# A change to a kernel

A Trainium2 kernel in Tile for eight cores. Each change is traced through the code before it is run; then its result is given, and at the end why.

## The inputs

From the reference program:

~~~python
kernel_name = 'mk_flamingo_gated_d1_seqx_r4_9703c6'
~~~

The reference program's inputs, by name, type and shape, before any split over the cores:

~~~text
x: bfloat16 [8, 256, 512]
ctx_2048: bfloat16 [8, 256, 512]
g_xattn: bfloat16 [1]
g_ffn: bfloat16 [1]
L0_xattn_ssm_kernel: bfloat16 [32, 512]
L0_xattn_D: bfloat16 [32]
L0_ffn_W1: bfloat16 [6, 2048, 512]
L0_ffn_B1: bfloat16 [6, 2048]
L0_ffn_W2: bfloat16 [6, 512, 2048]
L0_ffn_B2: bfloat16 [6, 512]
L0_ffn_LN_G: bfloat16 [5, 512]
L0_ffn_LN_B: bfloat16 [5, 512]
~~~

## The kernel

This version passes the check below.

~~~python
from concourse import mybir
import concourse.bass as bass
from concourse.ap import AP
from concourse.masks import make_identity
BF = mybir.dt.bfloat16
F32 = mybir.dt.float32
I32 = mybir.dt.int32
ALU = mybir.AluOpType
ACT = mybir.ActivationFunctionType
ALLC = ("core_a", "core_b", "hbm")
GROUPS = [list(range(8))]
NB = 6
EPS = 1e-5
MAGIC = float(0x5F3759DF)
def input_shard_spec():
    return {
        "x": (None, ALLC, None),
        "ctx_2048": (None, ALLC, None),
        "L0_xattn_ssm_kernel": (ALLC, None),
        "L0_xattn_D": (ALLC,),
        "L0_ffn_W1": (None, "hbm", ("core_a", "core_b")),
        "L0_ffn_W2": (None, None, ALLC),
    }
def view(ap, dims, offset=0):
    return AP(tensor=ap.tensor, offset=ap.offset + offset, ap=[list(ap.ap[0])] + [list(d) for d in dims])
def kernel(tc, ins, outs):
    nc = tc.nc
    W1, W2 = ins["L0_ffn_W1"], ins["L0_ffn_W2"]
    ssm = ins["L0_xattn_ssm_kernel"]
    out = outs[0]
    def rsqrt_steps(pool, v, shape, tag, dt=F32):
        y = pool.tile(shape, F32, name="nw_y" + tag)
        a = pool.tile(shape, F32, name="nw_a" + tag)
        h = pool.tile(shape, F32, name="nw_h" + tag)
        p = pool.tile(shape, F32, name="nw_p" + tag)
        r = pool.tile(shape, dt, name="nw_r" + tag)
        c = 0.375 ** 0.5
        V = nc.vector
        return r, [
            lambda: V.tensor_scalar(y[:].bitcast(I32), v.bitcast(I32), -0.5, MAGIC, ALU.mult, ALU.add),
            lambda: V.tensor_tensor(a[:], y[:], y[:], ALU.mult),
            lambda: V.scalar_tensor_tensor(h[:], a[:], c, v, ALU.mult, ALU.mult),
            lambda: V.scalar_tensor_tensor(p[:], h[:], -10.0 / 3.0 * c, h[:], ALU.add, ALU.mult),
            lambda: V.scalar_tensor_tensor(r[:], p[:], 1.875, y[:], ALU.add, ALU.mult),
        ]
    PE, ACTE, DVE, SP = mybir.EngineType.PE, mybir.EngineType.Activation, mybir.EngineType.DVE, mybir.EngineType.SP
    with (
        tc.sbuf_pool(name="const", bufs=1) as cp,
        tc.sbuf_pool(name="wb", bufs=3) as wb,
        tc.sbuf_pool(name="stage", bufs=2) as sp,
        tc.sbuf_pool(name="act", bufs=2) as ap_,
        tc.sbuf_pool(name="small", bufs=1) as sm,
        tc.psum_pool(name="psa", bufs=4) as psa,
        tc.psum_pool(name="psb", bufs=3) as psb,
        tc.psum_pool(name="pss", bufs=1) as pss,
        tc.tile_pool(name="dram", bufs=1, space=bass.MemoryType.DRAM) as dp,
        tc.manual_schedule(engines={PE, ACTE, DVE, SP}),
    ):
        nc.scalar.preload_act_table(ACT.Gelu)
        xr = cp.tile([128, 2, 512], BF, name="xr")
        cr = cp.tile([128, 2, 512], BF, name="cr")
        xf = ins["x"][:, :, :].rearrange("b r l -> (b r) l")
        cf = ins["ctx_2048"][:, :, :].rearrange("b r l -> (b r) l")
        s4 = cp.tile([4, 640], BF, name="s4")
        d4 = cp.tile([4, 1], BF, name="d4")
        T = cp.tile([128, 4, 512], BF, name="T")
        s_ = ssm[:, :]
        gg = cp.tile([128, 2], BF, name="gg")
        nc.sync.dma_start(out=cr[:], in_=cf.rearrange("(t p) l -> p t l", p=128))
        nc.scalar.dma_start(out=xr[:], in_=xf.rearrange("(t p) l -> p t l", p=128))
        nc.sync.dma_start(out=s4[:, 128:640], in_=ssm[:, :])
        nc.scalar.dma_start(out=d4[:], in_=ins["L0_xattn_D"][:].rearrange("(p o) -> p o", o=1))
        nc.sync.dma_start(out=T[:, :, 128:512], in_=AP(tensor=s_.tensor, offset=s_.offset + 1, ap=[[1, 128], [512, 4], [1, 384]]))
        for i, nm in enumerate(("g_xattn", "g_ffn")):
            g_ = ins[nm][:]
            nc.scalar.dma_start(out=gg[:, i:i + 1], in_=AP(tensor=g_.tensor, offset=g_.offset, ap=[[0, 128], [1, 1]]))
        w1n, w2n = {}, {}
        def load_w1(blk):
            w1n[blk] = sp.tile([128, 8, 128], BF, name="w1n")
            nc.sync.dma_start(out=w1n[blk][:].rearrange("p q d -> p (q d)"), in_=W1[blk].rearrange("(p q) d -> p (q d)", p=128))
        def load_w2(blk):
            w2n[blk] = sp.tile([128, 4, 256], BF, name="w2n")
            nc.sync.dma_start(out=w2n[blk][:].rearrange("p q h -> p (q h)"), in_=W2[blk].rearrange("(p q) h -> p q h", p=128))
        def load_w(blk):
            load_w1(blk)
            load_w2(blk)
        load_w1(0)
        nc.vector.memset(s4[:, 0:128], 0.0)
        ident = cp.tile([128, 128], BF, name="ident")
        make_identity(nc, ident[:])
        onesm = cp.tile([128, 128], BF, name="onesm")
        nc.vector.memset(onesm[:], 1.0 / 512.0)
        junk = pss.tile([128, 2, 128], F32, name="st")
        def warm(n):
            for _ in range(n):
                nc.tensor.matmul(junk[:, 0], lhsT=onesm[:], rhs=onesm[:], start=True, stop=True)
        warm(24)
        perm = cp.tile([128, 4, 12, 4], BF, name="perm")
        idv = ident[:].rearrange("p (b h r) -> p h r b", b=4, h=4)
        for h in range(4):
            nc.vector.tensor_copy(perm[:, h, 0:8], idv[:, h])
        nc.vector.tensor_copy(perm[:, :, 8:12].rearrange("p h r b -> p h (r b)"), perm[:, :, 0:4].rearrange("p h r b -> p h (r b)"))
        w1b, w2b = {}, {}
        def gather(dst, parts):
            with tc.collective(replica_groups=GROUPS, shared_outs=[dst[:]], sems=1) as cc:
                (recv,) = cc.sems
                inc = 0
                for d, s, rep, kw in parts:
                    inc += cc.remote_dma_broadcast_einops(d, s, remote_sem=recv, repeat=rep, **kw)
                cc.wait_inc(recv, inc, acquire=[dst[:]])
        def prep(blk, which):
            if which == 1:
                t = sp.tile([128, 4, 32, 8], BF, name="w1t")
                src = t[:].rearrange("p a j q -> p a (j q)")
                def step(i):
                    nc.vector.transpose(t[:, 2 * i:2 * i + 2].rearrange("p a j q -> p q a j"),
                                        w1n[blk][:].rearrange("p q (a i) -> p q a i", a=4)[:, :, 2 * i:2 * i + 2])
            else:
                t = sp.tile([128, 4, 2, 32, 4], BF, name="w2t")
                src = t[:].rearrange("p a e j q -> p a (e j q)")
                def step(i):
                    nc.vector.transpose(t[:, :, i].rearrange("p a j q -> p q a j"),
                                        w2n[blk][:].rearrange("p q (e a i) -> p e q a i", e=2, a=4)[:, i])
            return src, step
        def send(blk, which, src):
            w = (w1b, w2b)[which - 1]
            buf = w[blk] = wb.tile([128, 8, 4, 256], BF, name="wbuf")
            gather(buf, [(buf[32 * a:32 * a + 32], src[:, a, :], "R (b i) x -> S i R b x", dict(sizes=dict(b=4))) for a in range(4)])
        def send_first(which, t):
            w = (w1b, w2b)[which - 1]
            buf = w[0] = wb.tile([128, 8, 4, 256], BF, name="wbuf")
            gather(buf, [(buf[:].rearrange("p r b x -> p r (b x)"), t, "R p f -> S p R f", {})])
        crev = cp.tile([128, 2, 512], BF, name="crev")
        for t in range(2):
            nc.vector.tensor_copy(crev[:, t], cr[:, t, ::-1])
        nc.vector.tensor_tensor(s4[:, 128:129], s4[:, 128:129], d4[:], ALU.add)
        for h in range(4):
            sv = s4[h:h + 1, :]
            nc.sync.dma_start(out=T[:, h, 0:128], in_=AP(tensor=sv.tensor, offset=sv.offset + 1, ap=[list(sv.ap[0]), [1, 128], [1, 128]]))
        cx = [cp.tile([128, 4, 4, 48], BF, name="cx%d" % t) for t in range(2)]
        qx = [cp.tile([128, 4, 4, 48], BF, name="qx%d" % t) for t in range(2)]
        def to_feature(src, dst, t, rev, dve=True):
            for l2 in range(2):
                ps = psa.tile([128, 2, 192], F32, name="pa")
                for i in range(2):
                    lb = 2 * l2 + i
                    s = (3 - lb) if rev else lb
                    nc.tensor.matmul(ps[:, i], lhsT=src[:, t, 128 * s:128 * s + 128], rhs=perm[:].rearrange("p h r b -> p (h r b)"),
                                     start=(i == 0), stop=True, skip_group_check=True)
                o = dst[t][:, 2 * l2:2 * l2 + 2].rearrange("p l h c -> p l (h c)")
                if l2 == 0 and dve:
                    nc.vector.tensor_copy(o, ps[:])
                else:
                    nc.scalar.copy(o, ps[:])
        kv = {}
        def make_kv(eng, t, mb):
            if mb == 0:
                kv[t] = ap_.tile([128, 4, 4, 160], BF, name="kv", bufs=2)
            c0 = cx[t][:, mb, :, 0:32]
            eng.tensor_tensor(
                view(kv[t][:, mb], [[160, 4], [32, 5], [1, 32]]),
                view(c0, [[48, 4], [0, 5], [1, 32]]),
                view(c0, [[48, 4], [4, 5], [1, 32]]), ALU.mult)
        load_w2(0)
        to_feature(crev, cx, 0, True)
        to_feature(crev, cx, 1, True, dve=False)
        warm(6)
        psw = psb.tile([128, 8, 128], BF, name="pb")
        for q_ in range(8):
            nc.tensor.transpose(psw[:, q_], w1n[0][:, q_], ident[:])
        w1x = sp.tile([128, 4, 32, 8], BF, name="w1t")
        nc.scalar.copy(w1x[:], psw[:].rearrange("p q (b j) -> p b j q", b=4))
        send_first(1, w1x[:].rearrange("p b j q -> p (b j q)"))
        tg = cp.tile([128, 2], F32, name="tg")
        nc.scalar.activation(tg[:], gg[:], ACT.Tanh)
        q = cp.tile([128, 2, 512], BF, name="q")
        def q_tasks(t):
            st_ = sm.tile([128, 6], F32, name="bst%d" % t)
            mv = sm.tile([128, 2], F32, name="mv%d" % t)
            ve = sm.tile([128, 1], F32, name="ve%d" % t)
            rsg = sm.tile([128, 1], F32, name="rsg%d" % t)
            r, steps = rsqrt_steps(sm, ve[:], [128, 1], "q%d" % t)
            return [
                lambda: nc.vector.bn_stats(st_[:], xr[:, t]),
                lambda: nc.vector.bn_aggr(mv[:], st_[:]),
                lambda: nc.vector.tensor_scalar(ve[:], mv[:, 1:2], EPS, None, ALU.add),
            ] + steps + [
                lambda: nc.vector.tensor_tensor(rsg[:], r[:], tg[:, 0:1], ALU.mult),
                lambda: nc.vector.tensor_scalar(q[:, t], xr[:, t], mv[:, 0:1], rsg[:], ALU.subtract, ALU.mult),
            ]
        Q = q_tasks(0)
        Q[0]()
        for mb in range(4):
            make_kv(nc.vector, 0, mb)
            Q[mb + 1]()
        for f in Q[5:]:
            f()
        Q = q_tasks(1)
        for mb in range(4):
            make_kv(nc.gpsimd, 1, mb)
        def w2_first():
            w2x = sp.tile([128, 4, 2, 32, 4], BF, name="w2t")
            psw = psb.tile([128, 2, 4, 128], BF, name="pb")
            for e in range(2):
                for q_ in range(4):
                    nc.tensor.transpose(psw[:, e, q_], w2n[0][:, q_, 128 * e:128 * e + 128], ident[:])
                nc.scalar.copy(w2x[:, :, e], psw[:, e].rearrange("p q (k j) -> p k j q", k=4))
            send_first(2, w2x[:].rearrange("p k e j q -> p (k e j q)"))
        b1n = cp.tile([96, 128], BF, name="b1n")
        nc.sync.dma_start(out=b1n[:], in_=ins["L0_ffn_B1"][:, :].rearrange("b (g c) -> (b g) c", c=128))
        pn = cp.tile([64, 128], BF, name="pn")
        nc.sync.dma_start(out=pn[0:24], in_=ins["L0_ffn_B2"][:, :].rearrange("b (k c) -> (b k) c", c=128))
        nc.sync.dma_start(out=pn[24:44], in_=ins["L0_ffn_LN_G"][:, :].rearrange("b (k c) -> (b k) c", c=128))
        nc.sync.dma_start(out=pn[44:64], in_=ins["L0_ffn_LN_B"][:, :].rearrange("b (k c) -> (b k) c", c=128))
        load_w(1)
        b2row = cp.tile([128, 512], BF, name="b2row")
        bl = ins["L0_ffn_B2"][5:6, :]
        nc.sync.dma_start(out=b2row[:], in_=AP(tensor=bl.tensor, offset=bl.offset, ap=[[0, 128], [1, 512]]))
        def ln_state(half):
            return sm.tile([128, 2, 4, 128], BF, name="zq%d" % half)
        def ln_tasks(half, zq, blk, res):
            o = {}
            def sums():
                a = sm.tile([128, 2, 2, 128], BF, name="zs%d" % half)
                nc.vector.tensor_tensor(a[:], zq[:, :, 0:2], zq[:, :, 2:4], ALU.add)
                o["s"] = sm.tile([128, 2, 128], BF, name="zt%d" % half)
                nc.vector.tensor_tensor(o["s"][:], a[:, :, 0], a[:, :, 1], ALU.add)
            def stat():
                o["st"] = pss.tile([128, 2, 128], F32, name="st")
                nc.tensor.matmul(o["st"][:].rearrange("p a b -> p (a b)"), lhsT=onesm[:], rhs=o["s"][:].rearrange("p a b -> p (a b)"), start=True, stop=True)
            def msq():
                o["m2"] = sm.tile([128, 128], F32, name="m2%d" % half)
                nc.scalar.activation(o["m2"][:], o["st"][:, 0], ACT.Square)
            def cent():
                o["t"] = sm.tile([128, 4, 128], BF, name="lt%d" % half)
                nc.vector.tensor_tensor(o["t"][:], zq[:, 0], o["st"][:, 0].unsqueeze(1).broadcast_to([128, 4, 128]), ALU.subtract)
            def rsq():
                v = sm.tile([128, 128], F32, name="lv%d" % half)
                nc.vector.scalar_tensor_tensor(v[:], o["st"][:, 1], EPS, o["m2"][:], ALU.add, ALU.subtract)
                o["r"], steps = rsqrt_steps(sm, v[:], [128, 128], "l%d" % half, BF)
                for f in steps:
                    f()
            def norm():
                o["x"] = ap_.tile([128, 4, 128], BF, name="xh%d" % half)
                nc.vector.tensor_tensor(o["x"][:], o["t"][:], o["r"][:].unsqueeze(1).broadcast_to([128, 4, 128]), ALU.mult)
                if blk is None:
                    res[half] = o["x"]
                else:
                    res[half] = ap_.tile([128, 4, 128], BF, name="xo%d" % half)
            def aff():
                if blk is None:
                    return
                for k in range(4):
                    gc = PT[:, 24 + blk * 4 + k:25 + blk * 4 + k]
                    bc = PT[:, 44 + blk * 4 + k:45 + blk * 4 + k]
                    if k % 2 == 0:
                        nc.vector.tensor_scalar(res[half][:, k], o["x"][:, k], gc, bc, ALU.mult, ALU.add)
                    else:
                        nc.scalar.activation(res[half][:, k], o["x"][:, k], ACT.Identity, bias=bc, scale=gc)
            return dict(sums=sums, stat=stat, msq=msq, cent=cent, rsq=rsq, norm=norm, aff=aff)
        ys, att, x1, xcur, x1tok, pr = {}, {}, {}, {}, {}, {}
        first = {}
        def conv(t, lb):
            ys[t, lb] = ap_.tile([128, 4, 160], BF, name="ys", bufs=6)
            for h2 in range(2):
                y = psa.tile([128, 2, 160], F32, name="pa")
                for i in range(2):
                    for mb in range(lb + 1):
                        u = lb - mb
                        nc.tensor.matmul(y[:, i], lhsT=T[:, 2 * h2 + i, 128 * u:128 * u + 128], rhs=kv[t][:, mb, 2 * h2 + i, :],
                                         start=(i == 0 and mb == 0), stop=(mb == lb), skip_group_check=True)
                nc.scalar.copy(ys[t, lb][:, 2 * h2:2 * h2 + 2], y[:])
        def prods(t, lb):
            p = pr[t, lb] = ap_.tile([128, 4, 256], BF, name="pr", bufs=3)
            y = ys[t, lb]
            qa = qx[t][:, lb, :, 0:32]
            nc.vector.tensor_tensor(view(p[:], [[256, 4], [32, 5], [1, 32]]), view(y[:], [[160, 4], [32, 5], [1, 32]]),
                                    view(qa, [[48, 4], [0, 5], [1, 32]]), ALU.mult)
            (nc.gpsimd if t else nc.vector).tensor_tensor(view(p[:], [[256, 4], [32, 3], [1, 32]], 160), view(y[:], [[160, 4], [32, 3], [1, 32]], 32),
                                    view(qa, [[48, 4], [4, 3], [1, 32]], 4), ALU.mult)
        def combine(t, lb):
            if t not in att:
                first[t] = lb
                att[t] = psb.tile([128, 4, 128], F32, name="pb")
            p = pr[t, lb]
            o = att[t][:, lb]
            mm = [(o, xr[:, t, 128 * lb:128 * lb + 128], perm[:, :, 0:8].rearrange("p h r b -> p h (r b)"))]
            for d in range(5):
                n = (8 - d) * 4
                mm.append((view(o, [[32, 4], [1, n]], 4 * d), ident[:], p[:, :, 32 * d:32 * d + n]))
                if d:
                    mm.append((view(o, [[32, 4], [1, 4 * d]]), ident[:], p[:, :, 32 * d + n:32 * d + 32]))
            for d in range(3):
                mm.append((o, ident[:], p[:, :, 160 + 32 * d:192 + 32 * d]))
            for i, (oo, l, r) in enumerate(mm):
                nc.tensor.matmul(oo, lhsT=l, rhs=r, start=(lb == first[t] and i == 0), stop=(i == len(mm) - 1), skip_group_check=True)
        def att_out(t):
            zq = x1[t] = cp.tile([128, 2, 4, 128], BF, name="x1_%d" % t)
            av = att[t][:].rearrange("p k (r b) -> p k r b", b=4)
            nc.vector.tensor_copy(zq[:, 0].rearrange("p k (b r) -> p k r b", b=4), av)
            nc.scalar.activation(zq[:, 1].rearrange("p k (b r) -> p k r b", b=4), av, ACT.Square)
            return ln_tasks(t, zq, None, xcur)
        conv(0, 1)
        conv(0, 0)
        w2_first()
        conv(0, 2)
        to_feature(q, qx, 0, False)
        Q[0]()
        conv(0, 3)
        prods(0, 1)
        Q[1]()
        Q[2]()
        prods(0, 0)
        Q[3]()
        Q[4]()
        conv(1, 0)
        prods(0, 2)
        Q[5]()
        Q[6]()
        prods(0, 3)
        for f in Q[7:]:
            f()
        combine(0, 1)
        combine(0, 0)
        combine(0, 2)
        to_feature(q, qx, 1, False, dve=False)
        combine(0, 3)
        L = att_out(0)
        L["sums"]()
        conv(1, 1)
        L["stat"]()
        L["msq"]()
        L["cent"]()
        L["rsq"]()
        L["norm"]()
        conv(1, 2)
        prods(1, 0)
        psp = psb.tile([128, 160], BF, name="pb")
        nc.tensor.transpose(psp[:, 0:96], b1n[:], ident[0:96, 0:96])
        nc.tensor.transpose(psp[:, 96:160], pn[:], ident[0:64, 0:64])
        B1T = cp.tile([128, 96], F32, name="B1T")
        nc.scalar.copy(B1T[:], psp[:, 0:96])
        PT = cp.tile([128, 64], F32, name="PT")
        nc.scalar.copy(PT[:], psp[:, 96:160])
        conv(1, 3)
        prods(1, 1)
        prods(1, 2)
        prods(1, 3)
        def w1_phase(blk, half, at):
            h = ap_.tile([128, 16, 128], BF, name="h%d" % half, bufs=1)
            x = xcur[half]
            for hb in range(16):
                g, e = hb // 2, hb % 2
                ps = psa.tile([128, 128], F32, name="pa")
                for k in range(4):
                    nc.tensor.matmul(ps[:], lhsT=w1b[blk][:, k * 2 + g // 4, g % 4, 128 * e:128 * e + 128],
                                     rhs=x[:, k], start=(k == 0), stop=(k == 3))
                nc.scalar.activation(h[:, hb], ps[:], ACT.Gelu, bias=B1T[:, blk * 16 + hb:blk * 16 + hb + 1])
                for f in at.get(hb, ()):
                    f()
            return h
        def w2_phase(blk, half, h, at):
            zq = ln_state(half)
            x = xcur[half]
            for k in range(4):
                ps = psb.tile([128, 128], F32, name="pb")
                for hb in range(16):
                    g, e = hb // 2, hb % 2
                    nc.tensor.matmul(ps[:], lhsT=w2b[blk][:, g, k, 128 * e:128 * e + 128], rhs=h[:, hb],
                                     start=(hb == 0), stop=(hb == 15))
                nc.vector.scalar_tensor_tensor(zq[:, 0, k], ps[:], PT[:, blk * 4 + k:blk * 4 + k + 1], x[:, k],
                                               ALU.add, ALU.add)
                if k == 1:
                    nc.scalar.activation(zq[:, 1, 0:2], zq[:, 0, 0:2], ACT.Square)
                for f in at.get(k, ()):
                    f()
            L = ln_tasks(half, zq, blk, xcur)
            L["sq"] = lambda: nc.vector.tensor_tensor(zq[:, 1, 2:4], zq[:, 0, 2:4], zq[:, 0, 2:4], ALU.mult)
            return L
        def x1_tok(half):
            ps = psb.tile([128, 512], BF, name="pb")
            for k in range(4):
                nc.tensor.transpose(ps[:, 128 * k:128 * k + 128], x1[half][:, 0, k], ident[:])
            x1tok[half] = cp.tile([128, 512], BF, name="x1tok%d" % half)
            nc.scalar.copy(x1tok[half][:], ps[:])
        base, rds = {}, {}
        def make_base(half):
            ps = psb.tile([128, 512], BF, name="pb")
            for k in range(4):
                nc.tensor.transpose(ps[:, 128 * k:128 * k + 128], xcur[half][:, k], ident[:])
            t0 = sm.tile([128, 512], F32, name="bs0", bufs=1)
            nc.vector.tensor_tensor(t0[:], ps[:], b2row[:], ALU.add)
            base[half] = sm.tile([128, 512], F32, name="bs1_%d" % half, bufs=1)
            nc.vector.scalar_tensor_tensor(base[half][:], t0[:], tg[:, 1:2], x1tok[half][:], ALU.mult, ALU.add)
        def out_piece(blk, half, h, d0, dn):
            ps = psb.tile([128, dn], F32, name="pb")
            k0, kn = d0 // 128, dn // 128
            for hb in range(16):
                g, e = hb // 2, hb % 2
                nc.tensor.matmul(ps[:], lhsT=h[:, hb], rhs=w2b[blk][:, g, k0:k0 + kn, 128 * e:128 * e + 128],
                                 start=(hb == 0), stop=(hb == 15))
            ot = sm.tile([128, dn], BF, name="ot%d_%d" % (half, d0), bufs=1)
            nc.vector.scalar_tensor_tensor(ot[:], ps[:], tg[:, 1:2], base[half][:, d0:d0 + dn], ALU.mult, ALU.add)
            rd = dp.tile([4, 256, dn], BF, name="rd%d_%d" % (half, d0))
            with tc.collective(replica_groups=GROUPS, shared_outs=[rd[:, :, :]], sems=1) as cc:
                (recv,) = cc.sems
                inc = cc.remote_dma_broadcast_einops(rd[:, :, :].rearrange("b (R r) l -> b R r l", R=8), ot[:], remote_sem=recv,
                                                     repeat="R (b r) l -> S b R r l", sizes=dict(b=4))
                cc.wait_inc(recv, inc, acquire=[rd[:, :, :]])
            nc.sync.dma_start(out=out[4 * half:4 * half + 4, :, d0:d0 + dn].rearrange("b n l -> (b n) l"), in_=rd[:, :, :].rearrange("b n l -> (b n) l"))
        def sched(L):
            return {0: [L["sq"], L["sums"]] if "sq" in L else [L["sums"]], 5: [L["stat"]],
                    6: [L["msq"], L["cent"], L["rsq"], L["norm"]], 15: [L["aff"]]}
        def add(at, i, f):
            at.setdefault(i, []).append(f)
        def add_prep(a2, blk, which, k):
            if blk < NB:
                src, step = prep(blk, which)
                add(a2, k, lambda: step(0))
                add(a2, k + 1, lambda: (step(1), send(blk, which, src)))
        at = {}
        for i, lb in enumerate((0, 1, 2, 3)):
            add(at, 6 + 2 * i, lambda lb=lb: combine(1, lb))
        LB = []
        add(at, 12, lambda: LB.append(att_out(1)))
        add(at, 12, lambda: LB[0]["sums"]())
        add(at, 15, lambda: LB[0]["stat"]())
        Lprev = None
        for blk in range(NB):
            last = blk == NB - 1
            for half in range(2):
                a1, a2 = {}, {}
                if blk == 0 and half == 0:
                    a1 = at
                elif not (last and half):
                    a1 = sched(Lprev)
                if half == 0:
                    if blk == 0:
                        add_prep(a2, 1, 1, 0)
                    add_prep(a2, blk + 1, 2, 2 if blk == 0 else 0)
                else:
                    add_prep(a2, blk + 2, 1, 0)
                if half == 0 and blk + 2 < NB:
                    load_w(blk + 2)
                h = w1_phase(blk, half, a1)
                if blk == 0 and half == 0:
                    L = LB[0]
                    a2.setdefault(0, [])[:0] = [L["msq"], L["cent"]]
                    a2.setdefault(1, [])[:0] = [L["rsq"]]
                    a2.setdefault(2, [])[:0] = [L["norm"]]
                if blk == 1:
                    add(a2, 3, lambda: x1_tok(half))
                if not last:
                    Lprev = w2_phase(blk, half, h, a2)
                    continue
                make_base(half)
                for d0 in ((0,) if half == 0 else (0, 256)):
                    out_piece(blk, half, h, d0, 512 if half == 0 else 256)
~~~

## The check

Each version is built for the chip and then run in the instruction-level simulator with its race detector on. The run must end, and the outputs must be finite and agree with the reference within bounds. A version can fail by a data race, a semaphore race, a deadlock, NaN or inf, wrong values, a read of memory that it has not written, or a refusal by the build. The simulator fills memory that was never written with NaN and refuses most reads of bytes that still belong to an earlier tile. Tile gives a tile its slot at its first write; tiles of one tag take their slots in the order in which the code first writes them, while other ready work may be reordered; a deadlock over slots is found when the kernel is built.

## Change 1, to the kernel above

~~~diff
--- before.py
+++ after.py
@@ -78,20 +78,21 @@
         def load_w1(blk):
             w1n[blk] = sp.tile([128, 8, 128], BF, name="w1n")
             nc.sync.dma_start(out=w1n[blk][:].rearrange("p q d -> p (q d)"), in_=W1[blk].rearrange("(p q) d -> p (q d)", p=128))
-        def load_w2(blk):
+        def load_w2(blk, eng=nc.sync):
             w2n[blk] = sp.tile([128, 4, 256], BF, name="w2n")
-            nc.sync.dma_start(out=w2n[blk][:].rearrange("p q h -> p (q h)"), in_=W2[blk].rearrange("(p q) h -> p q h", p=128))
+            eng.dma_start(out=w2n[blk][:].rearrange("p q h -> p (q h)"), in_=W2[blk].rearrange("(p q) h -> p q h", p=128))
         def load_w(blk):
             load_w1(blk)
             load_w2(blk)
         load_w1(0)
+        load_w2(0, nc.scalar)
         nc.vector.memset(s4[:, 0:128], 0.0)
         ident = cp.tile([128, 128], BF, name="ident")
         make_identity(nc, ident[:])
         onesm = cp.tile([128, 128], BF, name="onesm")
         nc.vector.memset(onesm[:], 1.0 / 512.0)
-        junk = pss.tile([128, 2, 128], F32, name="st")
         def warm(n):
+            junk = psb.tile([128, 2, 128], F32, name="pb")
             for _ in range(n):
                 nc.tensor.matmul(junk[:, 0], lhsT=onesm[:], rhs=onesm[:], start=True, stop=True)
         warm(24)
@@ -136,7 +137,7 @@
         nc.vector.tensor_tensor(s4[:, 128:129], s4[:, 128:129], d4[:], ALU.add)
         for h in range(4):
             sv = s4[h:h + 1, :]
-            nc.sync.dma_start(out=T[:, h, 0:128], in_=AP(tensor=sv.tensor, offset=sv.offset + 1, ap=[list(sv.ap[0]), [1, 128], [1, 128]]))
+            (nc.sync if h < 2 else nc.gpsimd).dma_start(out=T[:, h, 0:128], in_=AP(tensor=sv.tensor, offset=sv.offset + 1, ap=[list(sv.ap[0]), [1, 128], [1, 128]]))
         cx = [cp.tile([128, 4, 4, 48], BF, name="cx%d" % t) for t in range(2)]
         qx = [cp.tile([128, 4, 4, 48], BF, name="qx%d" % t) for t in range(2)]
         def to_feature(src, dst, t, rev, dve=True):
@@ -161,7 +162,6 @@
                 view(kv[t][:, mb], [[160, 4], [32, 5], [1, 32]]),
                 view(c0, [[48, 4], [0, 5], [1, 32]]),
                 view(c0, [[48, 4], [4, 5], [1, 32]]), ALU.mult)
-        load_w2(0)
         to_feature(crev, cx, 0, True)
         to_feature(crev, cx, 1, True, dve=False)
         warm(6)
@@ -200,11 +200,11 @@
             make_kv(nc.gpsimd, 1, mb)
         def w2_first():
             w2x = sp.tile([128, 4, 2, 32, 4], BF, name="w2t")
-            psw = psb.tile([128, 2, 4, 128], BF, name="pb")
             for e in range(2):
+                psw = psb.tile([128, 4, 128], BF, name="pb")
                 for q_ in range(4):
-                    nc.tensor.transpose(psw[:, e, q_], w2n[0][:, q_, 128 * e:128 * e + 128], ident[:])
-                nc.scalar.copy(w2x[:, :, e], psw[:, e].rearrange("p q (k j) -> p k j q", k=4))
+                    nc.tensor.transpose(psw[:, q_], w2n[0][:, q_, 128 * e:128 * e + 128], ident[:])
+                nc.scalar.copy(w2x[:, :, e], psw[:].rearrange("p q (k j) -> p k j q", k=4))
             send_first(2, w2x[:].rearrange("p k e j q -> p (k e j q)"))
         b1n = cp.tile([96, 128], BF, name="b1n")
         nc.sync.dma_start(out=b1n[:], in_=ins["L0_ffn_B1"][:, :].rearrange("b (g c) -> (b g) c", c=128))
@@ -271,7 +271,7 @@
                                          start=(i == 0 and mb == 0), stop=(mb == lb), skip_group_check=True)
                 nc.scalar.copy(ys[t, lb][:, 2 * h2:2 * h2 + 2], y[:])
         def prods(t, lb):
-            p = pr[t, lb] = ap_.tile([128, 4, 256], BF, name="pr", bufs=3)
+            p = pr[t, lb] = ap_.tile([128, 4, 256], BF, name="pr", bufs=4)
             y = ys[t, lb]
             qa = qx[t][:, lb, :, 0:32]
             nc.vector.tensor_tensor(view(p[:], [[256, 4], [32, 5], [1, 32]]), view(y[:], [[160, 4], [32, 5], [1, 32]]),
@@ -297,43 +297,45 @@
         def att_out(t):
             zq = x1[t] = cp.tile([128, 2, 4, 128], BF, name="x1_%d" % t)
             av = att[t][:].rearrange("p k (r b) -> p k r b", b=4)
-            nc.vector.tensor_copy(zq[:, 0].rearrange("p k (b r) -> p k r b", b=4), av)
-            nc.scalar.activation(zq[:, 1].rearrange("p k (b r) -> p k r b", b=4), av, ACT.Square)
+            nc.scalar.copy(zq[:, 0].rearrange("p k (b r) -> p k r b", b=4), av)
+            nc.vector.tensor_tensor(zq[:, 1], zq[:, 0], zq[:, 0], ALU.mult)
             return ln_tasks(t, zq, None, xcur)
         conv(0, 1)
         conv(0, 0)
-        w2_first()
+        Q[0]()
+        to_feature(q, qx, 0, False)
         conv(0, 2)
-        to_feature(q, qx, 0, False)
-        Q[0]()
-        conv(0, 3)
         prods(0, 1)
         Q[1]()
+        conv(0, 3)
         Q[2]()
         prods(0, 0)
+        w2_first()
         Q[3]()
         Q[4]()
         conv(1, 0)
         prods(0, 2)
+        combine(0, 1)
         Q[5]()
         Q[6]()
         prods(0, 3)
+        combine(0, 0)
         for f in Q[7:]:
             f()
-        combine(0, 1)
-        combine(0, 0)
+        conv(1, 1)
         combine(0, 2)
         to_feature(q, qx, 1, False, dve=False)
         combine(0, 3)
         L = att_out(0)
         L["sums"]()
-        conv(1, 1)
+        conv(1, 2)
         L["stat"]()
         L["msq"]()
         L["cent"]()
         L["rsq"]()
         L["norm"]()
-        conv(1, 2)
+        conv(1, 3)
+        warm(16)
         prods(1, 0)
         psp = psb.tile([128, 160], BF, name="pb")
         nc.tensor.transpose(psp[:, 0:96], b1n[:], ident[0:96, 0:96])
@@ -342,7 +344,6 @@
         nc.scalar.copy(B1T[:], psp[:, 0:96])
         PT = cp.tile([128, 64], F32, name="PT")
         nc.scalar.copy(PT[:], psp[:, 96:160])
-        conv(1, 3)
         prods(1, 1)
         prods(1, 2)
         prods(1, 3)
@@ -420,11 +421,13 @@
                 add(a2, k + 1, lambda: (step(1), send(blk, which, src)))
         at = {}
         for i, lb in enumerate((0, 1, 2, 3)):
-            add(at, 6 + 2 * i, lambda lb=lb: combine(1, lb))
+            add(at, 3 + 2 * i, lambda lb=lb: combine(1, lb))
         LB = []
-        add(at, 12, lambda: LB.append(att_out(1)))
-        add(at, 12, lambda: LB[0]["sums"]())
-        add(at, 15, lambda: LB[0]["stat"]())
+        add(at, 9, lambda: LB.append(att_out(1)))
+        add(at, 9, lambda: LB[0]["sums"]())
+        add(at, 14, lambda: LB[0]["stat"]())
+        for nm in ("msq", "cent", "rsq", "norm"):
+            add(at, 15, lambda nm=nm: LB[0][nm]())
         Lprev = None
         for blk in range(NB):
             last = blk == NB - 1
@@ -443,11 +446,6 @@
                 if half == 0 and blk + 2 < NB:
                     load_w(blk + 2)
                 h = w1_phase(blk, half, a1)
-                if blk == 0 and half == 0:
-                    L = LB[0]
-                    a2.setdefault(0, [])[:0] = [L["msq"], L["cent"]]
-                    a2.setdefault(1, [])[:0] = [L["rsq"]]
-                    a2.setdefault(2, [])[:0] = [L["norm"]]
                 if blk == 1:
                     add(a2, 3, lambda: x1_tok(half))
                 if not last:
~~~

### Trace

1. The diff, hunk by hunk.
- `load_w2` gains `eng=nc.sync`. `load_w2(0, nc.scalar)` is issued right after `load_w1(0)`, and the later `load_w2(0)` goes. Tag `w2n`, two slots.
- `junk` moves from pss tag `st` (one bank) into `warm`, as a new psb tile of tag `pb` (three banks) per call.
- The `T[:, h, 0:128]` loads for h = 2, 3 go to gpsimd.
- `w2_first` takes two `pb` tiles of [128,4,128] BF instead of one of [128,2,4,128].
- `pr` goes from 3 to 4 slots.
- `att_out` copies on ScalarE and squares on VectorE from bf16 `zq[:, 0]`.
- The middle block is reordered: `Q`, `to_feature`, `conv`, `w2_first`, `combine`. A `warm(16)` is added.
- `combine(1, lb)` moves to hb 3, 5, 7, 9; `att_out(1)` and `sums` to 9, `stat` to 14, the rest to 15. The `a2` insertions are removed.

2. W2 load. The out view is the same `w2n[blk][:].rearrange("p q h -> p (q h)")` with the same source; both sides are bf16, so there is no cast. The Trainium skill's DMA page makes a plain load on SP or ACT an HWDGE DMA, so the scalar queue is legal. The reader is `w2n[0][:, q_, 128 * e:...]` in `w2_first`, after the load under the same name. `load_w(1)` takes the second slot; `load_w(2)`, in block 0 half 0, needs slot 0, whose readers (the transposes) are earlier on PE. This closes.

3. T loads on gpsimd. The source is `offset=sv.offset + 1, ap=[list(sv.ap[0]), [1, 128], [1, 128]]`: columns 1 to 1+127+127 = 255 of one row of `s4`. Columns 0:128 come from the memset, 128:256 from the load of `s4[:, 128:640]`, and column 128 is corrected by the add of `d4`. All stand earlier in the code. The partition dim is dim 0 with count 1; later dims stay inside the row. The destination names each element once, and T[:, :, 128:512] is disjoint. There is no transpose, cast or accumulate, and no PSUM.
Could the change of queue lose an order? Tile makes the semaphores from the accesses, so `conv` still waits for both loads. VectorE 2-port modes may delay the descriptors, which costs time only. Closed.

4. Slots of `pb`, three banks, in first-write order: `junk`(24) A, `junk`(6) B, w1 `psw` C, `w2_first` e=0 A, e=1 B, `att[0]` C, `junk`(16) A, `psp` B, `att[1]` C, then the `w2_phase` tiles.
- Does a junk tile without a reader ever free its bank? Its only accessors are matmuls, and a release depends on all accessors, so it frees when they end.
- e=0 needs A: `warm(24)` is far earlier on PE. e=1 needs B: `warm(6)`, likewise.
- `att[0]` needs C: `nc.scalar.copy(w1x[:], ...)` precedes it on ACT and depends on transposes already issued.
- `junk`(16) needs A, freed by the first `w2x` copy; `psp` needs B, freed by the second.
- `att[1]` needs C: freed by `nc.scalar.copy(zq[:, 0]..., av)` of `att_out(0)`, issued before `w1_phase`. That copy waits for `combine(0, 3)`, also earlier on PE.
No cycle in this table.

5. PSUM bits. `combine(0, 1)` is first, so `first[0] = 1`, and its i = 0 matmul alone has start, over the whole bank. The next three blocks have start false and find clear bits at their columns on their first matmul, which covers all 128 columns of the block (`perm[:, :, 0:8]` gives 4×32). The interleaved conv and `to_feature` tiles are in psa, whose banks are different. The junk matmuls start and stop in their own bank. For t = 1, `first[1] = 0` with the same pattern. Closed.

6. Middle order on DVE and PE.
- DVE: Q[0] for t = 1, the `to_feature(q, qx, 0)` copy, prods(0,1), Q[1], Q[2], prods(0,0), Q[3], Q[4], prods(0,2), Q[5], Q[6], prods(0,3), Q[7:]. All ten Q tasks run, in dependency order.
- PE: conv(0,1), conv(0,0), feature, conv(0,2), conv(0,3), w2 transposes, conv(1,0), combine(0,1), combine(0,0), conv(1,1), combine(0,2), feature 1, combine(0,3).
- feature 0 reads `q[:, 0]`, written by the first Q list, before. prods(0,1) reads `qx[0]` after both halves are copied. feature 1 comes after `Q[7:]`, which writes `q[:, 1]`.
- combine(0,1) needs pr(0,1), which needs ys(0,1) and qx[0]; each producer stands earlier on its engine.
- psa has four slots; in this middle part every occupant is a conv or feature tile whose ACT or DVE copy is issued with it, so each wait points backwards.
No engine waits on a later instruction of its own queue.

7. `ys`, six slots: (0,1), (0,0), (0,2), (0,3), (1,0), (1,1). Then conv(1,2) reuses ys(0,1), read by prods(0,1) earlier on DVE (t = 0 keeps both parts on VectorE). conv(1,3) reuses ys(0,0), read earlier too. Closed.

8. `pr`, four slots: (0,1), (0,0), (0,2), (0,3), then (1,0) to (1,3) reuse them in that order. Each needs the matching combine, all issued before prods(1,0). Under three slots prods(1,3) would need combine(1,0); with four it does not, so the earlier combines are freer. The fourth slot costs 4·256·2 = 2048 bytes per partition. wb takes 48 KiB, stage 16, act about 41, const about 29 and small about 20, near 155 KiB of about 208. Closed.

9. Does the gpsimd half of prods(1, lb) race? It writes columns 160:256 of `pr`, VectorE writes 0:160, and combine reads both through tracked accesses. gpsimd reads only SBUF. The gathers keep the order w1 then w2 before the prods of t = 1. The inside of the collective is not printed; nothing shown makes either send depend on a later gpsimd instruction.

10. `att_out`. ScalarE reads PSUM fp32 and writes SBUF bf16 with the views the previous pair used. `tensor_tensor(zq[:, 1], zq[:, 0], zq[:, 0])` has both inputs in SBUF at one start partition, so no quadrant hazard. `zq[:, 0]` is written by the copy before it, cross-engine, and Tile waits. Squaring bf16 values instead of fp32 moves the variance by rounding only, and `L["sq"]` already does so in every block. No wrong values follow.

11. The `at` schedule. Key 9 holds combine(1,3), then `att_out(1)`, then `sums`, in append order. Key 14 has `stat`, key 15 `msq, cent, rsq, norm`; the lambda binds `nm=nm`, and LB is filled at 9. `norm` sets `xcur[1]` before `w1_phase(0, 1)` reads it, and `w2_phase(0, 0)` reads `xcur[0]`, set by the first LN.
Tag `st`, one bank: LN 0's readers are `msq`, `cent` and `rsq`, all issued before; LN 1's readers end at hb 15; the next `stat` is at hb 5 of half 1. The removed `a2` insertions held exactly these four calls, so nothing runs twice or is missing. `a2` keeps `add_prep` only.

12. Does PE at hb 3 block on something behind it? combine(1,0) needs prods(1,0), which needs conv(1,0) and `qx[1]`, both before `w1_phase`. hb 9 needs prods(1,3), which needs conv(1,3), also before. Closed.

13. Weighing. No fault was met. The riskiest new access is `att[1]` taking bank C at hb 3, closed by the `att_out(0)` copy that frees it before `w1_phase`. What remains is the unprinted interplay of the gpsimd DMAs with the collectives, and the rounding in step 10. The forecast is a pass.

Verdict before the run: it passes the check (chance of passing: 84 in 100).

### Result

The version passed the check.

## Why change 1 passed

A near version deadlocked:

~~~text
concourse.bass_interp.DeadlockException: Deadlock detected!
Tile w1n_1064 (needed by I-1065, InstDMACopy from kernel.py::80) is waiting for a slot of tag 'w1n' (without tag= or offset=, a tile's tag is its name) of pool 'stage' (bufs=2); all of that tag's slots are held by w1n_277, w1n_576.
Tile st_498 (needed by I-499, InstMatmult from kernel.py::230) is waiting for a slot of tag 'st' (without tag= or offset=, a tile's tag is its name) of pool 'pss' (bufs=1); all of that tag's slots are held by st_148.
If the tiles on a line above must be live at the same time, raise bufs= for their tag or give some of them another tag.
[cut]
~~~

From that version to this one:

~~~diff
--- before.py
+++ after.py
@@ -92,6 +92,6 @@
         onesm = cp.tile([128, 128], BF, name="onesm")
         nc.vector.memset(onesm[:], 1.0 / 512.0)
-        junk = pss.tile([128, 2, 128], F32, name="st")
         def warm(n):
+            junk = psb.tile([128, 2, 128], F32, name="pb")
             for _ in range(n):
                 nc.tensor.matmul(junk[:, 0], lhsT=onesm[:], rhs=onesm[:], start=True, stop=True)
~~~

The place most likely to break is the new `warm(16)`, which stands after `L["stat"]()`. The rule is that a tile's release depends on all its accessors, and `pss` has one slot for tag `st`.

In the near version `junk = pss.tile([128, 2, 128], F32, name="st")` is made once, and every `warm` call writes it. Its last matmuls are those of `warm(16)`, behind the `stat` matmul on PE, whose order `manual_schedule` fixes. So `stat` waits for the slot and the slot waits for PE to pass `stat`. The message shows this: `st_498`, needed by the InstMatmult I-499, waits while `st_148` holds the slot. The `w1n_1064` line is likely a consequence; the message does not name its link.

This version writes `junk = psb.tile([128, 2, 128], F32, name="pb")` inside `warm`, so each call has its own tile, released after its own matmuls, and `st` belongs to the layer norms alone. The third junk takes the slot freed by the first `w2x` copy, issued earlier. In the passing kernel the shared junk was safe because `warm(6)`, its last user, preceded every `stat`.

On a chip. No chip run of this version is shown, and a pass in the simulator leaves that open.

The trace in hindsight. The forecast was right. Step 4 decided it: it asked whether junk frees its bank and counted the three `pb` slots correctly. It did not say what the move out of `st` prevents, and step 11 counted `st` without naming junk.

Step 8 is false in "small about 20": the larger tiles of `sm` alone make 24,064 bytes, 23.5 KiB; the total stays far below 208 KiB. Step 10 is false in "`L["sq"]` already does so in every block": `w2_phase` is not called for the last block, so blocks 0 to 4 only. Step 11's "`a2` keeps `add_prep` only" holds for block 0; in block 1 `a2` also gets `x1_tok`.

Step 9 rested on the unprinted inside of the collective. The pass settles that doubt for the simulator, and the rounding doubt of step 10.

To carry over. When a new use of a long-lived scratch tile is added under manual scheduling, check whether another tile of its single-slot tag is first written before that use on the same engine.
